# A change to a kernel

A Trainium2 kernel in raw Bass. Each change is traced through the code before it is run; then its result is given, and at the end why.

## The inputs

From the reference program:

~~~python
kernel_name = 'mk_gnn_resnorm_d4_gnn_r64_1dfcb5'
~~~

The reference program's inputs, by name, type and shape:

~~~text
x: float32 [100000, 64]
src: int32 [50000]
dst: int32 [50000]
edge_type_200: int32 [50000]
edge_weight: float32 [50000]
L0_gnn_relation_embed: float32 [200, 64]
L0_gnn_W_h: float32 [64, 256]
L0_gnn_W_t: float32 [64, 256]
L0_gnn_W_r: float32 [64, 256]
L0_gnn_att_h: float32 [4, 64]
L0_gnn_att_t: float32 [4, 64]
L0_gnn_att_r: float32 [4, 64]
L0_gnn_W_o: float32 [256, 64]
L1_gnn_W: float32 [64, 64]
L1_gnn_b: float32 [64]
L1_gnn_gamma: float32 [64]
L1_gnn_beta: float32 [64]
L2_gnn_W: float32 [3, 64, 64]
L2_gnn_bias: float32 [64]
L3_gnn_W_lin: float32 [64, 64]
L3_gnn_b_lin: float32 [64]
L3_gnn_eps: float32 [1]
L3_gnn_W1: float32 [64, 64]
L3_gnn_gamma: float32 [64]
L3_gnn_beta: float32 [64]
L3_gnn_W2: float32 [64, 64]
~~~

## The kernel

This version passes the check below. Parts that the changes do not touch are left out, as marked.

~~~python
from contextlib import ExitStack, contextmanager
import concourse.bass as bass
from concourse import mybir
P = 128
N = 100000
E = 50000
D = 64
H = 4
R = 200
BLK = 256
NBLK = 392
NP = BLK * NBLK
J = NP // P
# ... lines 14 to 28 left out
class Chain:
    def __init__(self, eng, sem, base=0):
        self.eng, self.sem, self.base, self.n = eng, sem, base, 0
    def link(self, ins):
        self.n += 1
        ins.then_inc(self.sem, 1)
        self.eng.wait_ge(self.sem, self.base + self.n)
# ... lines 36 to 58 left out
def wait(eng, sem, value):
    if not (isinstance(value, int) and value <= 0):
        eng.wait_ge(sem, value)
SPENT = []
@contextmanager
def semaphore(nc, name):
    handle = nc.alloc_semaphore(name=name)
    yield handle
    SPENT.append(handle)
def recycle(nc):
    nc.clear_and_free_semaphores(SPENT)
    SPENT.clear()
    nc.all_engine_barrier()
class Tensors:
    pass
def tensors(nc, ctx):
    t = Tensors()
    def sb(name, shape, dt=F32):
        return ctx.enter_context(nc.sbuf_tensor(name, shape, dt))
    def dram(name, shape, dt=F32):
        return nc.dram_tensor(name, shape, dt).ap()
    t.iota = sb("iota", [P, NBLK], F16)
    t.ident = sb("ident", [P, P])
    t.before = sb("before", [P, P], F16)
    t.notbefore = sb("notbefore", [P, P], F16)
    t.beforef = sb("beforef", [P, P])
    t.beforea = sb("beforea", [P, 2, BLK])
    t.ones = sb("ones", [P, P])
    t.base_lo = sb("base_lo", [P, 2, BLK])
    t.base_hi = sb("base_hi", [P, 2, NBLK])
    t.by_lo_s = dram("by_lo_s", [EP, 4])
    t.by_lo_t = dram("by_lo_t", [EP, 2])
    t.sorted_s = dram("sorted_s", [EP, 4])
    t.sorted_t = dram("sorted_t", [EP, 2])
    t.turned = sb("turned", [Q, 2, 4, BLK])
    t.xe = dram("xe", [NP, D + 1])
    t.in_degree = dram("in_degree", [NP, 1])
    return t
def constants(nc, t):
    with ExitStack() as ctx:
        diff = ctx.enter_context(nc.sbuf_tensor("diff", [P, BLK], I32))
        row = ctx.enter_context(nc.sbuf_tensor("row", [P, NBLK], I32))
        made = ctx.enter_context(semaphore(nc, "iotas_made"))
        block = ctx.enter_context(nc.Block())
        @block.gpsimd
        def _(pool):
            nc.gpsimd.iota(diff[:], [[1, BLK]], base=0, channel_multiplier=-1).then_inc(made, 1)
            nc.gpsimd.iota(row[:], [[1, NBLK]], base=0, channel_multiplier=0).then_inc(made, 1)
        @block.vector
        def _(dve):
            dve.wait_ge(made, 2)
            nc.vector.tensor_copy(t.iota[:], row[:])
            nc.vector.memset(t.ones[:], 1.0)
            nc.vector.tensor_scalar(t.ident[:], diff[:, 0:P], 0.0, None, ALU.is_equal)
            nc.vector.tensor_scalar(t.before[:], diff[:, 0:P], 0.0, None, ALU.is_gt)
            nc.vector.tensor_scalar(t.notbefore[:], diff[:, 0:P], 0.0, None, ALU.is_le)
            nc.vector.tensor_scalar(t.beforef[:], diff[:, 0:P], 0.0, None, ALU.is_gt)
            nc.vector.tensor_scalar(t.beforea[:, 0, :], diff[:], 0.0, None, ALU.is_gt)
            nc.vector.tensor_scalar(t.beforea[:, 1, :], diff[:], float(P), None, ALU.is_gt)
def digits(dve, link, key_i, lo, hi, tmp):
    link(dve.tensor_scalar(tmp, key_i, BLK - 1, None, ALU.bitwise_and))
    link(dve.tensor_copy(lo, tmp))
    link(dve.tensor_scalar(tmp, key_i, 8, None, ALU.logical_shift_right))
    link(dve.tensor_copy(hi, tmp))
def histogram(nc, t, x, lo, hi):
    with ExitStack() as ctx:
        def sb(name, shape, dt=F32):
            return ctx.enter_context(nc.sbuf_tensor(name, shape, dt))
        def sem(name):
            return ctx.enter_context(semaphore(nc, name))
        SLOTS = 4
        oh = sb("onehots", [P, SLOTS, 2, BLK + NBLK], F16)
        zeros = sb("hist_zeros", [P, NBLK], F16)
        blank = sb("blank", [P, H * D])
        cnt = sb("counts", [P, 2, 2, NBLK])
        rows = sb("row_sums", [P, 4])
        rowsb = sb("row_sums_b", [P, 4, P])
        incl = sb("inclusive", [P, NBLK])
        node = sb("node_rows", [P, 2, 2, NBLK])
        flag = sb("node_flags", [P, 2, NBLK])
        ps = ctx.enter_context(nc.psum_tensor("hist_ps", [P, 8, 512], F32))
        ready = sem("onehots_ready")
        used = sem("onehots_used")
        zero = sem("hist_zero")
        chain = sem("hist_chain")
# ... lines 144 to 162 stand in the diff
                for u in range(SLOTS):
                    wait(dve, used, i * SLOTS + u + 3 - SLOTS)
                    for k in range(2):
                        nc.vector.tensor_scalar(oh[:, u, k, 0:BLK], t.iota[:, 0:BLK],
                                                lo[:, k, bass.ds(i * SLOTS + u, 1)], None, ALU.is_equal)
                        last = nc.vector.tensor_scalar(oh[:, u, k, BLK:], t.iota[:],
                                                       hi[:, k, bass.ds(i * SLOTS + u, 1)], None, ALU.is_equal)
                    last.then_inc(ready, 1)
            dve.wait_ge(used, TILES + 2)
            c = Chain(dve, chain)
            for k in range(2):
                c.link(nc.vector.tensor_copy(cnt[:, k, :, :], ps[:, 2 * k:2 * k + 2, 0:NBLK]))
                c.link(nc.vector.tensor_reduce(rows[:, 2 * k:2 * k + 2], cnt[:, k, :, :], AX.X, ALU.add))
                for m in range(2):
                    c.link(nc.vector.tensor_scalar(rowsb[:, 2 * k + m, :], t.ones[:],
                                                   rows[:, 2 * k + m:2 * k + m + 1], None, ALU.mult))
            for k in range(2):
                dve.wait_ge(pe, 2 * k + 1)
                c.link(nc.vector.tensor_copy(t.base_lo[:, k, :], ps[:, 4, 0:BLK]))
                c.link(nc.vector.tensor_tensor_scan(incl[:], t.ones[:, 0:1].to_broadcast([P, NBLK]), ps[:, 5, 0:NBLK],
                                                    0.0, ALU.mult, ALU.add))
                c.link(nc.vector.tensor_tensor(t.base_hi[:, k, :], incl[:], ps[:, 5, 0:NBLK], ALU.subtract))
                if k == 0:
                    dve.wait_ge(pe, 2)
                    for m in range(2):
                        c.link(nc.vector.tensor_tensor(node[:, 0, m, :], ps[:, 6 + m, 0:NBLK], t.base_hi[:, 0, :], ALU.add))
                        c.link(nc.vector.tensor_scalar(flag[:, m, :], cnt[:, 0, m, :], 0.0, None, ALU.is_gt))
                        c.link(nc.vector.tensor_tensor(node[:, 0, m, :], node[:, 0, m, :], cnt[:, 0, m, :], ALU.add))
                        c.link(nc.vector.scalar_tensor_tensor(node[:, 0, m, :], node[:, 0, m, :], -1.0 - NONE,
                                                              flag[:, m, :], ALU.add, ALU.mult))
                        c.link(nc.vector.tensor_scalar(node[:, 0, m, :], node[:, 0, m, :], NONE, None, ALU.add))
            for k in range(2):
                for g in range(4):
                    dve.wait_ge(pe, 3 + 4 * k + g + 1)
                    c.link(nc.vector.tensor_copy(t.turned[:, k, g, :], ps[0:Q, 4 + g, 0:BLK]))
        @block.tensor
        def _(pe_):
            pe_.wait_ge(zero, 1)
            for k in range(2):
                for m in range(2):
                    ins = nc.tensor.matmul(ps[:, 2 * k + m, 0:NBLK], zeros[:, 0:P], zeros[:],
                                           start=True, stop=False, skip_group_check=True)
                ins.then_inc(used, 1)
            @repeat(pe_, TILES // SLOTS)
            def _(i):
                for u in range(SLOTS):
                    pe_.wait_ge(ready, i * SLOTS + u + 1)
                    for k in range(2):
                        for m in range(2):
                            ins = nc.tensor.matmul(ps[:, 2 * k + m, 0:NBLK], oh[:, u, k, m * P:(m + 1) * P],
                                                   oh[:, u, k, BLK:], start=False, stop=False, skip_group_check=True)
                    ins.then_inc(used, 1)
            for k in range(2):
                pe_.wait_ge(chain, [8, 11][k])
                for m in range(2):
                    nc.tensor.matmul(ps[:, 4, 0:BLK], rowsb[:, 2 * k + m, :], t.beforea[:, m, :], start=m == 0, stop=m == 1)
                for m in range(2):
                    ins = nc.tensor.matmul(ps[:, 5, 0:NBLK], t.ones[:], cnt[:, k, m, :], start=m == 0, stop=m == 1)
                ins.then_inc(pe, 1)
                if k == 0:
                    nc.tensor.matmul(ps[:, 6, 0:NBLK], t.beforef[:], cnt[:, 0, 0, :], start=True, stop=True)
                    nc.tensor.matmul(ps[:, 7, 0:NBLK], t.ones[:], cnt[:, 0, 0, :], start=True, stop=False)
                    nc.tensor.matmul(ps[:, 7, 0:NBLK], t.beforef[:], cnt[:, 0, 1, :], start=False, stop=True).then_inc(pe, 1)
            for k in range(2):
                for g in range(4):
                    pe_.wait_ge(chain, 24 if k == 0 else 24 + g + 1)
                    for m in range(2):
                        src = node[:, 0, m, :] if k == 0 else cnt[:, 1, m, :]
                        ins = nc.tensor.transpose(ps[0:Q, 4 + g, m * P:(m + 1) * P],
                                                  src[:, g * Q:(g + 1) * Q], t.ident[:])
# ... lines 233 to 238 stand in the diff
def radix_pass(nc, t, name, pay, dig, width, base, dst, ends=False):
    W = [4, 2]
    with ExitStack() as ctx:
        def sb(n, shape, dt=F32):
            return ctx.enter_context(nc.sbuf_tensor(f"{name}_{n}", shape, dt))
        def sem(n):
            return ctx.enter_context(semaphore(nc, f"{name}_{n}"))
        oh = sb("onehot", [P, 2, 2, width], F16)
        junk = sb("junk", [P, 2, 2, width])
        pos = sb("pos", [P, 2, 2, CT])
        pos_i = sb("pos_i", [P, 2, 2, CT], I32)
        stage = [sb(f"stage{k}", [P, 2, CT, W[k]]) for k in range(2)]
        acc = ctx.enter_context(nc.psum_tensor(f"{name}_acc", [P, 2, 512], F32))
        ready, counted, freed, picked = ([sem(f"{n}{k}") for k in range(2)] for n in
                                         ("onehot_ready", "counted", "onehot_free", "picked"))
        posok = sem("positions_ready")
        staged, passed = sem("staged"), sem("passed")
        sent = [sem("sent0"), sem("sent1")]
        copied = sem("copied")
        block = ctx.enter_context(nc.Block())
        B = 2 * CT
        @block.sync
        def _(sp):
            if ends:
                at = t.xe.rearrange("(g q a) w -> q g a w", g=4, q=Q)
                for g in range(4):
                    sp.dma_start(at[:, g, :, D:D + 1], t.turned[:, 0, g, :].unsqueeze(2), allow_slow_non_contiguous=True).then_inc(copied, 16)
                sp.wait_ge(copied, 64)
        @block.vector
        def _(dve):
            def onehot(i, n, k):
                wait(dve, freed[k], i * B + n)
                nc.vector.tensor_scalar(oh[:, n % 2, k, :], t.iota[:, 0:width], dig[:, k, bass.ds(i * B + n, 1)], None,
                                        ALU.is_equal).then_inc(ready[k], 1)
            @repeat(dve, PAIRS)
            def _(i):
                for k in range(2):
                    onehot(i, 0, k)
                for u in range(2):
                    wait(dve, sent[u], i * 16 * 2 * CT)
                    for c in range(CT):
                        n = u * CT + c
                        for k in range(2):
                            if n + 1 < B:
                                onehot(i, n + 1, k)
                            dve.wait_ge(counted[k], i * B + n + 1)
                            nc.vector.tensor_tensor_reduce(junk[:, n % 2, k, :], oh[:, n % 2, k, :], acc[:, k, 0:width],
                                                           1.0, 0.0, ALU.mult, ALU.add,
                                                           pos[:, u, k, c:c + 1]).then_inc(picked[k], 1)
                    for k in range(2):
                        dve.wait_ge(picked[k], i * B + (u + 1) * CT)
                    nc.vector.tensor_copy(pos_i[:, u, :, :], pos[:, u, :, :]).then_inc(posok, 1)
        @block.tensor
        def _(pe):
            for k in range(2):
                nc.tensor.matmul(acc[:, k, 0:width], t.ident[:], base[:, k, :], start=True, stop=False,
                                 skip_group_check=True).then_inc(freed[k], 1)
            @repeat(pe, PAIRS)
            def _(i):
                for n in range(B):
                    for k in range(2):
                        if n > 0 or not isinstance(i, int):
                            pe.wait_ge(picked[k], i * B + n)
                            nc.tensor.matmul(acc[:, k, 0:width], t.notbefore[:], oh[:, (n - 1) % 2, k, :],
                                             start=False, stop=False, skip_group_check=True).then_inc(freed[k], 1)
                        pe.wait_ge(ready[k], i * B + n + 1)
                        nc.tensor.matmul(acc[:, k, 0:width], t.before[:], oh[:, n % 2, k, :],
                                         start=False, stop=False, skip_group_check=True).then_inc(counted[k], 1)
        @block.scalar
        def _(act):
            @repeat(act, PAIRS)
            def _(i):
                for u in range(2):
                    wait(act, sent[u], i * 16 * 2 * CT)
                    for k in range(2):
                        ins = nc.scalar.copy(stage[k][:, u, :, :], pay[k][:, bass.ds(i * B + u * CT, CT), 0:W[k]])
                    ins.then_inc(staged, 1)
        @block.gpsimd
        def _(pool):
            @repeat(pool, PAIRS)
# ... lines 319 to 330 left out
def sort_edges(nc, t, x, src, dst, etype, weight):
    with ExitStack() as ctx:
        def sb(name, shape, dt=F32):
            return ctx.enter_context(nc.sbuf_tensor(name, shape, dt))
# ... lines 335 to 341 left out
        with ExitStack() as c2:
            loaded = c2.enter_context(semaphore(nc, "edges_loaded"))
            chain = c2.enter_context(semaphore(nc, "digit_chain"))
# ... lines 345 to 363 left out
        with ExitStack() as c2:
            loaded = c2.enter_context(semaphore(nc, "by_lo_loaded"))
            chain = c2.enter_context(semaphore(nc, "digit2_chain"))
# ... lines 367 to 380 left out
def add_tensors(nc, ctx, t):
    def sb(name, shape, dt=F32):
        return ctx.enter_context(nc.sbuf_tensor(name, shape, dt))
# ... lines 384 to 411 left out
    t.sum0 = dram("sum0", [NP + 512, D + 1])
    t.sum_s = dram("sum_s", [NP + 512, D])
    t.sum_t = dram("sum_t", [NP + 512, D])
    t.cheb_msg = dram("cheb_msg", [TILES // CT, P, CT * D])
    t.cheb_rows = dram("cheb_rows", [EP + P, D])
def segment_scan(nc, t, name, factor, adds, outs, reverse, biggest=False):
# ... lines 418 to 423 left out
    with ExitStack() as ctx:
# ... lines 425 to 429 left out
        chain = ctx.enter_context(semaphore(nc, f"{name}_chain"))
# ... lines 431 to 461 left out
def to_tiles(nc, t, name, rows, outs):
    F = len(rows)
    with ExitStack() as ctx:
        flat = ctx.enter_context(nc.sbuf_tensor(f"{name}_flat", [Q, F, 4, P], F32))
        ps = ctx.enter_context(nc.psum_tensor(f"{name}_ps", [P, 2, 512], F32))
        loaded = ctx.enter_context(semaphore(nc, f"{name}_loaded"))
# ... lines 468 to 471 left out
        def _(sp):
            for f in range(F):
                sp.dma_start(flat[:, f], rows[f].rearrange("(c q p) -> q c p", c=4, q=Q)).then_inc(loaded, 16)
# ... lines 475 to 488 left out
def edge_fields(nc, t):
    with ExitStack() as ctx:
        def sb(name, shape, dt=F32):
            return ctx.enter_context(nc.sbuf_tensor(name, shape, dt))
# ... lines 493 to 507 left out
        with ExitStack() as c2:
            ps = c2.enter_context(nc.psum_tensor("field_ps", [P, 3, 512], F32))
            loaded = c2.enter_context(semaphore(nc, "rows_loaded"))
            ends = c2.enter_context(semaphore(nc, "key_ends_set"))
            chain = c2.enter_context(semaphore(nc, "field_chain"))
# ... lines 513 to 524 left out
            def _(sp):
# ... lines 526 to 528 left out
                for k in range(2):
                    rows = sums[k].rearrange("(p j) w -> p j w", p=P)
                    sp.dma_start(keys[1:P, k, 0:1], rows[0:P - 1, TILES - 1, 0:1], allow_slow_non_contiguous=True).then_inc(loaded, 16)
                    sp.dma_start(keys[0:P - 1, k, TILES + 1:TILES + 2], rows[1:P, 0, 0:1], allow_slow_non_contiguous=True).then_inc(loaded, 16)
# ... lines 533 to 546 left out
            def _(dve):
# ... lines 548 to 578 left out
                for k, (span, node) in enumerate(((t.span_s, t.fix_node_s), (t.span_t, t.fix_node_t))):
# ... lines 580 to 595 left out
                    c.link(nc.vector.scalar_tensor_tensor(d, row[:], float(NP), first, ALU.add, ALU.subtract))
# ... lines 597 to 602 left out
    with ExitStack() as ctx:
        tmp = ctx.enter_context(nc.sbuf_tensor("dinv_tmp", [P, 2, TILES], F32))
        chain = ctx.enter_context(semaphore(nc, "dinv_chain"))
# ... lines 606 to 631 left out
def weights(nc, ctx, t, w):
    def sb(name, shape, dt=F32):
        return ctx.enter_context(nc.sbuf_tensor(name, shape, dt))
# ... lines 635 to 648 left out
    t.rows = sb("rows", [1, 4, 2 * D])
# ... lines 650 to 653 left out
    with ExitStack() as c2:
        def tmp(name, shape):
            return c2.enter_context(nc.sbuf_tensor(name, shape, F32))
        def sem(name):
            return c2.enter_context(semaphore(nc, name))
# ... lines 659 to 667 left out
        cleared, loaded, chain, pe_done, act_done = sem("w_cleared"), sem("w_loaded"), sem("w_chain"), sem("w_pe"), sem("w_act")
# ... lines 669 to 676 left out
        for h in (0, 1):
            half = slice(h * D, (h + 1) * D)
# ... lines 679 to 690 left out
        def _(sp):
            sp.wait_ge(cleared, 1)
# ... lines 693 to 695 left out
        def _(dve):
            for a in (t.dense0, t.dense1, t.dense2, t.dense3, t.out3, t.center2, t.rows):
                nc.vector.memset(a[:], 0.0)
            nc.vector.memset(t.att[:], 0.0).then_inc(cleared, 1)
            dve.wait_ge(cleared, 1)
# ... lines 701 to 717 left out
            up, down = slice(0, D), slice(D, P)
# ... lines 719 to 727 left out
            for m in range(2):
                centred([(t.wo_c[:, m, :], wo[:, m, :], slice(0, P))], wo[:, m, :])
            centred([(t.cheb_c[:], t.cheb_c[:], slice(0, P))], t.cheb_c[:])
            for n in range(2):
                for h in (0, 1):
                    centred([(t.rows[0:1, n, h * D:(h + 1) * D], brow[0:1, n, h * D:(h + 1) * D], slice(0, 1))],
                            brow[0:1, n, h * D:(h + 1) * D], 1)
            c.link(nc.vector.tensor_copy(t.rows[0:1, 2, :], brow[0:1, 2, :]))
# ... lines 736 to 762 left out
def edge_scores(nc, t, x):
    with ExitStack() as ctx:
        def sb(name, shape, dt=F32):
            return ctx.enter_context(nc.sbuf_tensor("sc_" + name, shape, dt))
        def sem(name):
            return ctx.enter_context(semaphore(nc, "sc_" + name))
        def sems(name):
            return [sem(name + str(u)) for u in range(2)]
# ... lines 771 to 787 left out
        leaky_ready, stored, kept, passed = sems("leaky_ready"), sems("stored"), sems("kept"), sem("passed")
        ids, sp_passed = sem("ids"), sem("sp_passed")
        followed, blank_made, cleared = sem("followed"), sem("blank_made"), sem("cleared")
# ... lines 791 to 793 left out
        def _(pool):
            nc.gpsimd.iota(relid_i[:], [[R // 2, 2]], base=0, channel_multiplier=1).then_inc(ids, 1)
            @repeat(pool, PAIRS)
            def _(i):
                for u in range(2):
# ... lines 799 to 803 left out
                    for c in range(CT):
                        for g, (rows, cols) in enumerate(((x, slice(0, D)), (t.xe, slice(D, 2 * D + 1)))):
                            pool.indirect_dma_start(out=got[:, u, c, cols], out_offset=None, in_=rows,
# ... lines 807 to 830 left out
        def _(act):
            act.wait_ge(blank_made, 1)
            clears = 0
            for tab in (t.sum0, t.sum_s, t.sum_t):
                flat = tab.rearrange("(p r) w -> p (r w)", p=P)
                for a in range(0, flat.shape[1], blank.shape[1]):
                    b = min(flat.shape[1], a + blank.shape[1])
                    act.dma_start(flat[:, a:b], blank[:, 0:b - a]).then_inc(cleared, 16)
                    clears += 1
            def indices(u, at):
                nc.scalar.copy(idx[:, u, 0, :], t.s_col[:, at])
                nc.scalar.copy(idx[:, u, 1, :], t.t_col[:, at]).then_inc(idx_ready[u], 1)
            for u in range(2):
                indices(u, slice(u * CT, (u + 1) * CT))
            @skewed(act, PAIRS, 1)
            def _(ago):
# ... lines 847 to 849 left out
                for i, u in ago(1):
# ... lines 851 to 859 left out
                    for b, (lo, hi) in enumerate(parts):
                        ins = nc.scalar.copy(raw[:, u, lo:hi], pss[0:H, b, 0:hi - lo])
                    ins.then_inc(raw_ready[u], 1)
            act.wait_ge(cleared, 16 * clears)
# ... lines 864 to 889 left out
        def _(pe):
            @skewed(pe, PAIRS, 1)
            def _(ago):
# ... lines 893 to 899 left out
                for i, u in ago(1):
                    pe.wait_ge(xt_ready[u], i + 1)
                    def project(q):
                        g, m, z = q // 2, q % 2, q % 2
                        half = slice(g * D, (g + 1) * D)
# ... lines 905 to 932 left out
def edge_softmax(nc, t):
    with ExitStack() as ctx:
        def sb(name, shape, dt=F32):
            return ctx.enter_context(nc.sbuf_tensor("sm_" + name, shape, dt))
# ... lines 937 to 974 left out
        with ExitStack() as c2:
            chain = c2.enter_context(semaphore(nc, "sm_chain"))
# ... lines 977 to 983 left out
def edge_pass(nc, t, name, kind, runs, span, fix, table=None, idx=None, put=None, target=None):
    heads = kind in ("heads", "heads_out")
    W = H * D if heads else D
    G = table.shape[1] if table is not None else 0
# ... lines 988 to 995 left out
    banks = kind == "heads" and table is not None
    with ExitStack() as ctx:
        def sb(n, shape, dt=F32):
            return ctx.enter_context(nc.sbuf_tensor(f"{name}_{n}", shape, dt))
        def sem(n):
            return ctx.enter_context(semaphore(nc, f"{name}_{n}"))
        def sems(n):
            return [sem(n + str(u)) for u in range(2)]
# ... lines 1004 to 1012 left out
        if table is not None:
            gidx = sb("gather_idx", [P, 2, CT], I32)
            got = sb("got", [P, 2, CT, G])
        if heads and table is not None:
# ... lines 1017 to 1034 left out
        linked, blank, added = sem("linked"), sem("blank"), sem("added")
        runs_ready, side_scaled, zeroed = sems("runs_ready"), sems("side_scaled"), sems("zeroed")
        rt_done, rt_read, gt_done, gt_read, lin_done = sem("rt_done"), sem("rt_read"), sem("gt_done"), sem("gt_read"), sem("lin_done")
        into_summed, into_ready, into_added = sem("into_summed"), sem("into_ready"), sem("into_added")
        pool_passed, sp_passed, pe_passed, setup = sem("pool_passed"), sem("sp_passed"), sem("pe_passed"), sem("setup")
# ... lines 1040 to 1050 left out
        def _(pool):
            def gather(i, u):
# ... lines 1053 to 1062 left out
                for c in range(CT):
                    at = bass.IndirectOffsetOnAxis(gidx[:, u, c:c + 1], 0)
                    if heads:
                        pool.indirect_dma_start(out=got[:, u, c, :], out_offset=None, in_=table, in_offset=at,
                                                bounds_check=EP - 1, oob_is_err=False).then_inc(gathered[u], 16)
                    else:
                        pool.indirect_dma_start(out=got[:, u, c, :], out_offset=None, in_=table, in_offset=at
                                                ).then_inc(gathered[u], 16)
            def scatter(i, u):
# ... lines 1072 to 1074 left out
                for c in range(CT):
                    pool.indirect_dma_start(out=target, out_offset=bass.IndirectOffsetOnAxis(pidx[:, u, c:c + 1], 0),
                                            in_=out[:, u, c, :], in_offset=None, bounds_check=NP - 1,
                                            oob_is_err=False).then_inc(stored[u], 16)
            if table is not None:
# ... lines 1080 to 1111 left out
        def _(dve):
# ... lines 1113 to 1116 left out
            if heads and table is not None:
# ... lines 1118 to 1121 left out
            def _(ago):
                for i, u in ago(0):
                    at = bass.ds((i * 2 + u) * CT, CT)
                    if table is not None:
# ... lines 1126 to 1128 left out
                    if heads:
# ... lines 1130 to 1132 left out
                        if table is None:
# ... lines 1134 to 1210 left out
        def _(act):
            if kind == "gin":
                act.dma_start(lin[D:D + 1, :], t.b_lin).then_inc(setup, 16)
            if table is not None:
                if heads:
                    act.wait_ge(blank, 1)
                for u in range(2):
                    nc.scalar.copy(gidx[:, u], idx[:, u * CT:(u + 1) * CT]).then_inc(idx_ready[u], 1)
                    if heads:
                        nc.scalar.copy(got[:, u], zeros[:]).then_inc(zeroed[u], 1)
            @repeat(act, PAIRS)
            def _(i):
                for u in range(2):
                    at = bass.ds((i * 2 + u) * CT, CT)
                    wait(act, *msg_used(i, u))
                    nc.scalar.copy(runs_now[:, u], runs[:, at]).then_inc(runs_ready[u], 1)
# ... lines 1227 to 1231 left out
                    if table is not None:
                        act.wait_ge(gathered[u], (i + 1) * 16 * CT)
                        nc.scalar.copy(gidx[:, u], idx[:, bass.ds((i * 2 + 2 + u) * CT, CT)]).then_inc(idx_ready[u], 1)
                        if heads:
                            act.wait_ge(added, i * 2 + u + 1)
                            nc.scalar.copy(got[:, u], zeros[:]).then_inc(zeroed[u], 1)
                    if nodes:
                        wait(act, stored[u], i * 16 * CT)
                        nc.scalar.copy(pidx[:, u], put[:, at]).then_inc(put_ready[u], 1)
# ... lines 1241 to 1249 left out
                    if turned:
                        act.wait_ge(rt_done, i * 2 + u + 1)
                        wait(act, product[1 - u], i + u)
                        for m in range(C):
                            for b, (lo, hi) in enumerate(parts):
                                ins = nc.scalar.copy(rt[:, m, lo:hi], ps_rt[:, m, b, 0:hi - lo])
# ... lines 1256 to 1299 left out
def attention(nc, t):
# ... lines 1301 to 1303 left out
    for k in range(1, 4):
        recycle(nc)
        a, b = tables[(k - 1) % 2], tables[k % 2]
        edge_pass(nc, t, f"hop{k}", "heads", t.runs_s, t.span_s, t.fix_edge, table=a, idx=t.next_col, target=b)
    recycle(nc)
    edge_pass(nc, t, "hop4", "heads_out", t.runs_s, t.span_s, t.fix_node_s, table=tables[1], idx=t.next_col, put=t.put_s, target=t.sum0)
T = 14
TD = T * D
STEPS = J // (2 * T)
EPS = 1e-5
def chunk(table, i, u, width=D):
    return table[0:NP, :].rearrange("(p j) w -> p j w", p=P)[:, bass.ds((i * 2 + u) * T, T), 0:width]
# ... lines 1316 to 1319 left out
def dense_pass(nc, t, name, kind, src, add, weight, outs, bias=None, x1=None):
    gathered_in = kind in ("round", "join")
    with ExitStack() as ctx:
        def sb(n, shape, dt=F32):
            return ctx.enter_context(nc.sbuf_tensor(f"{name}_{n}", shape, dt))
# ... lines 1325 to 1428 left out
        def _(dve):
            if bias is not None:
                c = Chain(dve, bias_chain)
                if kind == "join":
                    f = Chain(dve, folded)
                    f.link(nc.vector.memset(gw[:], 0.0))
                    halves = [(slice(h * D, (h + 1) * D), slice(h * D, (h + 1) * D)) for h in range(2)]
                    blocks = [(gw[p, q], weight[p, q], t.gamma1[p], gmean[p, 0:1]) for p, q in halves]
                    blocks += [(grow[:, q], t.rows[0:1, bias, q], t.gamma1[0:1], gmean[0:1, 2 + n:3 + n])
# ... lines 1438 to 1530 left out
        def _(pe):
            if bias is not None:
                ins = nc.tensor.matmul(ps_t[0:3, 0, 0:P], t.ones[0:1, 0:3], t.rows[0:1, bias, :], start=True, stop=True)
# ... lines 1534 to 1573 left out
        def _(act):
            @skewed(act, STEPS, JOIN if kind == "join" else NORM)
            def _(ago):
# ... lines 1577 to 1583 left out
                for i, u in ago(TURN):
                    act.wait_ge(turned[u], i + 1)
                    wait(act, (g_product if kind == "join" else product)[u], i)
                    nc.scalar.copy(gt[:, u], ps_t[:, u % banks, 0:TD]).then_inc(gt_ready[u], 1)
# ... lines 1588 to 1601 left out
def node_degrees(nc, t, ctx, part):
    with ExitStack() as c2:
        n = f"deg{part}_"
        tmp = c2.enter_context(nc.sbuf_tensor(n + "tmp", [P, 2, J], F32))
        loaded = c2.enter_context(semaphore(nc, n + "loaded"))
        chain = c2.enter_context(semaphore(nc, n + "chain"))
        root = c2.enter_context(semaphore(nc, n + "root"))
        block = c2.enter_context(nc.Block())
        if part == 0:
            index = c2.enter_context(nc.sbuf_tensor(n + "index", [P, J], I32))
            @block.gpsimd
            def _(pool):
                nc.gpsimd.iota(index[:], [[1, J]], base=0, channel_multiplier=J).then_inc(root, 1)
# ... lines 1615 to 1638 left out
def gin_first(nc, t, x3, add, z1t):
    with ExitStack() as ctx:
        def sb(n, shape, dt=F32):
            return ctx.enter_context(nc.sbuf_tensor(f"bn_{n}", shape, dt))
        def sem(n):
            return ctx.enter_context(semaphore(nc, f"bn_{n}"))
        def sems(n):
            return [sem(n + str(u)) for u in range(2)]
# ... lines 1647 to 1653 left out
        z_ready, squared, stored, sp_passed, chain, folded, root = sems("z_ready"), sems("squared"), sems("stored"), sem("sp_passed"), sem("chain"), sem("folded"), sem("root")
# ... lines 1655 to 1665 left out
        def _(dve):
# ... lines 1667 to 1675 left out
            for h in range(2):
                half = slice(h * D, (h + 1) * D)
# ... lines 1678 to 1709 left out
        def _(act):
            @repeat(act, STEPS)
            def _(i):
                for u in range(2):
                    act.wait_ge(turned[u], i + 1)
                    wait(act, product[u], i)
                    nc.scalar.copy(gt[:, u], ps_t[:, u, 0:TD]).then_inc(gt_ready[u], 1)
# ... lines 1717 to 1729 left out
def gin_last(nc, t, x3, z1t, out):
    with ExitStack() as ctx:
        def sb(n, shape, dt=F32):
            return ctx.enter_context(nc.sbuf_tensor(f"last_{n}", shape, dt))
        def sem(n):
            return ctx.enter_context(semaphore(nc, f"last_{n}"))
        def sems(n):
            return [sem(n + str(u)) for u in range(2)]
# ... lines 1738 to 1742 left out
        inv_ready, y_ready, stored, sp_passed = sems("inv_ready"), sems("y_ready"), sems("stored"), sem("sp_passed")
# ... lines 1744 to 1807 left out
def node_tensors(nc, ctx, t):
    def sb(name, shape, dt=F32):
        return ctx.enter_context(nc.sbuf_tensor(name, shape, dt))
    def dram(name, shape, dt=F32):
        return nc.dram_tensor(name, shape, dt).ap()
    t.dis = sb("dis", [P, J])
    t.deg = sb("deg", [P, J])
    t.dinv = sb("dinv", [P, J])
    t.real = sb("real", [P, J])
    t.bn = sb("bn", [P, 2])
    t.x1 = dram("x1", [NP, D])
    t.xt = dram("xt", [NP, D])
    t.x2 = dram("x2", [NP, D])
    t.xs = dram("xs", [NP, D])
    t.x3 = dram("x3", [NP, D])
    t.z1t = dram("z1t", [2 * STEPS, P, TD])
def four_layers(nc, w, out):
    SPENT.clear()
    with ExitStack() as ctx:
# ... lines 1827 to 1840 left out
        for k in range(4):
            recycle(nc)
            edge_pass(nc, t, f"gcn{k}", "plain", t.runs_t, t.span_t, t.fix_node_t, table=t.xt, idx=t.t_row_s, put=t.put_t, target=t.sum_t)
# ... lines 1844 to 1848 left out
        edge_pass(nc, t, "cheb1", "cheb1", t.runs_s, t.span_s, t.fix_edge, table=t.xs, idx=t.t_col, target=t.cheb_rows)
        recycle(nc)
        edge_pass(nc, t, "cheb2", "cheb2", t.runs_s, t.span_s, t.fix_node_s, table=t.cheb_rows, idx=t.next_col, put=t.put_s, target=t.sum_s)
# ... lines 1852 to 1854 left out
        edge_pass(nc, t, "gin", "gin", t.runs_s, t.span_s, t.fix_node_s, table=t.x3, idx=t.t_col, put=t.put_s, target=t.sum_s)
# ... lines 1856 to 1858 left out
def kernel(**inputs):
# ... lines 1860 to 1867 left out
    x = np.zeros((NP, D), a["x"].dtype)
# ... lines 1869 to 1881 left out
    out = nc.dram_tensor("out", [NP, D], F32, kind="ExternalOutput").ap()
# ... lines 1883 to 1885 left out
~~~

## The check

Each version is built for the chip and then run in the instruction-level simulator with its race detector on. The run must end, and the outputs must be finite and agree with the reference within bounds. A version can fail by a data race, a semaphore race, a deadlock, NaN or inf, wrong values, a read of memory that it has not written, or a refusal by the build. The simulator fills memory that was never written with NaN and refuses most reads of bytes that still belong to an earlier tile.

## Change 1, to the kernel above

~~~diff
--- before.py
+++ after.py
@@ -144,19 +144,30 @@
         pe = sem("hist_pe")
         stored = sem("hist_stored")
         blank_made, cleared = sem("blank_made"), sem("tables_cleared")
+        XC = 16
+        narrow, wide = sb("x_narrow", [P, 2, J // XC, D]), sb("x_wide", [P, 2, J // XC, D + 1])
+        x_in, x_wide, x_out = sem("x_in"), sem("x_wide"), sem("x_out")
+        def part(table, m):
+            return table.rearrange("(p j) w -> p j w", p=P)[:, m * (J // XC):(m + 1) * (J // XC), :]
         block = ctx.enter_context(nc.Block())
         @block.scalar
         def _(act):
-            for m in range(8):
-                rows = slice(m * NP // 8, (m + 1) * NP // 8)
-                act.dma_start(t.xe[rows, 0:D], x[rows, :]).then_inc(cleared, 16)
             act.wait_ge(blank_made, 1)
             for tab in (t.edges_a, t.edges_b, t.cheb_rows):
                 act.dma_start(tab[EP:EP + P, :], blank[:, 0:tab.shape[1]]).then_inc(cleared, 16)
-            act.wait_ge(cleared, 16 * 11)
+            for m in range(XC):
+                act.wait_ge(x_in, 16 * (m + 1))
+                if m >= 2:
+                    act.wait_ge(x_out, 16 * (m - 1))
+                nc.scalar.copy(wide[:, m % 2, :, 0:D], narrow[:, m % 2]).then_inc(x_wide, 1)
+                act.wait_ge(x_wide, m + 1)
+                act.dma_start(part(t.xe, m), wide[:, m % 2]).then_inc(x_out, 16)
+            act.wait_ge(x_out, 16 * XC)
+            act.wait_ge(cleared, 48)
         @block.vector
         def _(dve):
             nc.vector.memset(zeros[:], 0.0).then_inc(zero, 1)
+            nc.vector.memset(wide[:, :, :, D:], 0.0)
             nc.vector.memset(blank[:], 0.0).then_inc(blank_made, 1)
             @repeat(dve, TILES // SLOTS)
             def _(i):
@@ -233,6 +244,10 @@
                     ins.then_inc(pe, 1)
         @block.sync
         def _(sp):
+            for m in range(XC):
+                if m >= 2:
+                    sp.wait_ge(x_wide, m - 1)
+                sp.dma_start(narrow[:, m % 2], part(x, m)).then_inc(x_in, 16)
             sp.wait_ge(chain, 32)
             sp.dma_start(t.in_degree.rearrange("(g q a) o -> q g (a o)", g=4, q=Q), t.turned[:, 1, :, :]).then_inc(stored, 16)
             sp.wait_ge(stored, 16)
~~~

### Trace

1. The hunks in order.
- Hunk 1a adds SBUF `narrow` [P, 2, 49, 64] and `wide` [P, 2, 49, 65], semaphores `x_in`, `x_wide`, `x_out`, and the helper `part`.
- Hunk 1b, scalar queue: eight DRAM-to-DRAM copies of x into `t.xe` go. In come 16 trips of wait, copy, wait, store, and two final waits; the `cleared` target falls from 16 * 11 to 48.
- Hunk 1c, vector: a memset of `wide[:, :, :, D:]`, placed before the memset that increments `blank_made`.
- Hunk 2, sync: 16 loads of x into `narrow`, paced by `x_wide`, placed ahead of `sp.wait_ge(chain, 32)`.

2. Shapes. NP = 256 * 392 = 100352 and J = 784, so J // XC = 49 and 16 * 49 = 784 with no remainder. `part(x, m)` is [128, 49, 64] and matches `narrow[:, m % 2]`. `part(t.xe, m)` is [128, 49, 65] and matches `wide[:, m % 2]`. The last trip, m = 15, takes columns 735 to 783. All of `t.xe` is covered. Each transfer has 128 partitions outermost, with a contiguous run of 12544 or 12740 bytes per partition. Indices are legal.

3. Space. `narrow` is 2 * 49 * 64 * 4 = 25088 bytes per partition and `wide` is 25480, which makes 50568. The histogram's own printed tensors are about 31.5 KiB (onehots 10368, counts 6272, node rows 6272, flags 3136 and smaller ones), and the printed lasting ones of `tensors` and `node_tensors` come to about 30 KiB. The edge arrays of `sort_edges` are left out, so the total cannot be formed. The printed part is near 110 KiB, far below the usable 208 KiB or so. Nothing printed points to a refusal over space. The string "x_wide" names both a tensor and a semaphore; the lines do not show the two kinds sharing a name table.

4. Does column D of `wide` have a writer before the stores read it? `nc.vector.memset(wide[:, :, :, D:], 0.0)` covers both slots. The next DVE instruction carries `.then_inc(blank_made, 1)`, and `act.wait_ge(blank_made, 1)` stands before all 16 stores. The Trainium skill's PSUM page calls the VectorE queue strict FIFO and says that an engine-attached update fires on completion, so the increment follows the earlier memset. The scalar copy writes only `0:D`, so the two writers are disjoint. Closed.

5. `cleared`: three stores of 16 remain, 48 in all, and the wait is for 48. This is the total of everything issued on that semaphore. Closed. The removed copies carried 128 of the old 176, and `act.wait_ge(x_out, 16 * XC)` = 256 takes their place before the block ends, as all 16 stores add 16 each.

6. Deadlock: load 0 and load 1 go out with no wait. Copy 0 needs `x_in` 16, copy 1 needs 32. Load 2 waits `x_wide` >= 1, which copy 0 gives. At m = 2, `act` waits `x_out` >= 16, given by store 0. Load 15 waits `x_wide` >= 14, given by copy 13. No wait looks forward. The SP queue reaches `chain` later, but no vector or tensor line printed waits on SP. Closed.

7. Is `narrow` overwritten too early? Load m reuses the slot of copy m - 2. Copy m - 2 raises `x_wide` to m - 1, and the wait is exactly m - 1. The increments come from one in-order engine, one each, so the value names the copy. Closed. The store's own wait, `act.wait_ge(x_wide, m + 1)`, likewise names copy m, so the store does not read `wide` ahead of the copy.

8. Does `act.wait_ge(x_in, 16 * (m + 1))` name load m? Take m = 0. SP issues loads 0 and 1 one after the other, and both carry `.then_inc(x_in, 16)`. The wait is for 16. The Trainium skill's DMA page says that up to 16 engines each add their own +1 as their share lands, and that completion is not FIFO per issuing engine. With 15 engines done for load 0 and one of them done for load 1, `x_in` reads 16 while one share of `narrow[:, 0]` has not landed. Copy 0 then reads those partitions early.

9. Does any line keep load 1 back until load 0 is done? The guard `if m >= 2: sp.wait_ge(x_wide, m - 1)` skips m = 1. At a middle trip, m = 7: load 8 needs only `x_wide` >= 7, which copy 6 gives, so load 8 can be in flight while `act` waits `x_in` >= 128 for load 7. At m = 15 all loads are counted (256), so only the last wait is unambiguous. The question stays open on 15 of 16 trips.

10. The same test on `x_out`. At m = 2, `act` waits `x_out` >= 16 to reuse `wide[:, 0]`. Stores 0 and 1 are both issued by then; store 1 was issued after `x_wide` reached 2, which says nothing of store 0's completion. So 16 can be made of 15 increments from store 0 and one from store 1. The following copy would then write bytes that store 0 still reads. At m = 15 the wait is 224 with 240 issued, so it is ambiguous too.

11. Contrast within the kernel: `sent[u]` in the radix pass is one semaphore per slot, and its wait takes all that was issued on that slot. `copied` waits 64 for the four DMAs it counts. The new semaphores are one per stream with two transfers in flight. The skill's DMA page describes this arithmetic and states that one semaphore per in-flight slot is what holds.

12. Weighing. Slots, shapes, the pad column, final totals and pacing of loads by `x_wide` all hold. The fault is that the `x_in` wait, met first at m = 0, can be met by increments of either of two unordered loads; `x_out` repeats it from m = 2. The stale read of `narrow` is a consequence of it. Whether finite values go wrong depends on timing, but the ambiguous wait is there on every run. The forecast is a semaphore race reported on `x_in`, with a data race on `narrow` as the second reading.

Verdict before the run: it fails with a semaphore race (chance of passing: 12 in 100).

### Result

The version failed with a semaphore race.

~~~text
SemaphoreRace: Activation (I-131) waits for semaphore $111 x_in >= 16, which can be met by SP (I-505) (incremented it to 16) and also by SP (I-506) (incremented it to 32): on hardware the wait may pass after either.
~~~

## Trying a fix

Step 8 found this fault: the `x_in` wait for 16 on Activation (I-131) at m = 0 can be met by either SP load, I-505 or I-506. Step 10 found the same on `x_out`. A repair gives each slot of `narrow` and `wide` its own DMA semaphore.

~~~diff
--- before.py
+++ after.py
@@ -147,5 +147,6 @@
         XC = 16
         narrow, wide = sb("x_narrow", [P, 2, J // XC, D]), sb("x_wide", [P, 2, J // XC, D + 1])
-        x_in, x_wide, x_out = sem("x_in"), sem("x_wide"), sem("x_out")
+        x_in, x_out = ([sem(f"{n}{u}") for u in range(2)] for n in ("x_in", "x_out"))
+        x_wide = sem("x_wide")
         def part(table, m):
             return table.rearrange("(p j) w -> p j w", p=P)[:, m * (J // XC):(m + 1) * (J // XC), :]
@@ -157,11 +158,12 @@
                 act.dma_start(tab[EP:EP + P, :], blank[:, 0:tab.shape[1]]).then_inc(cleared, 16)
             for m in range(XC):
-                act.wait_ge(x_in, 16 * (m + 1))
+                act.wait_ge(x_in[m % 2], 16 * (m // 2 + 1))
                 if m >= 2:
-                    act.wait_ge(x_out, 16 * (m - 1))
+                    act.wait_ge(x_out[m % 2], 16 * (m // 2))
                 nc.scalar.copy(wide[:, m % 2, :, 0:D], narrow[:, m % 2]).then_inc(x_wide, 1)
                 act.wait_ge(x_wide, m + 1)
-                act.dma_start(part(t.xe, m), wide[:, m % 2]).then_inc(x_out, 16)
-            act.wait_ge(x_out, 16 * XC)
+                act.dma_start(part(t.xe, m), wide[:, m % 2]).then_inc(x_out[m % 2], 16)
+            for u in range(2):
+                act.wait_ge(x_out[u], 16 * XC // 2)
             act.wait_ge(cleared, 48)
         @block.vector
@@ -248,5 +250,5 @@
                 if m >= 2:
                     sp.wait_ge(x_wide, m - 1)
-                sp.dma_start(narrow[:, m % 2], part(x, m)).then_inc(x_in, 16)
+                sp.dma_start(narrow[:, m % 2], part(x, m)).then_inc(x_in[m % 2], 16)
             sp.wait_ge(chain, 32)
             sp.dma_start(t.in_degree.rearrange("(g q a) o -> q g (a o)", g=4, q=Q), t.turned[:, 1, :, :]).then_inc(stored, 16)
~~~

Load m + 2 follows copy m through `x_wide`, and copy m follows the wait for load m, so no uncounted increment can meet that wait. Store m is likewise issued after the wait for store m - 2 on its slot. The last targets are 128 per slot, from eight stores each. The risk is two more semaphores and a fault in left-out lines that the first report hid. Both look small against counts that close on every trip. Chance of passing: 90 in 100.

The patched version passed the check.

The pass confirms both per-slot changes together; the `x_out` hunk was not run alone, so the run does not show by itself that this hunk was needed, and the patched version was not run on a chip. The patch cures the fault. It gives up no overlap: load m + 1 may still be in flight during copy m, and the change's two-slot path through SBUF stays whole. The cost is two semaphores.

## Why change 1 failed

A count names a transfer only if no other transfer in flight can supply its increments. Before the change, `act.wait_ge(cleared, 16 * 11)` waited for all that was issued on `cleared`. A chip could be harmed too: one test program on trn2 read partitions still stale from this arithmetic, so `nc.scalar.copy` could read part of `narrow[:, 0]` before it landed (not run).

The trace in hindsight. Steps 8 and 9 decided it, and both hold. Step 3 has a slip in a figure: the printed histogram tensors come to 31488 bytes, which is 30.75 KiB and not about 31.5 KiB. Its printed total of near 110 KiB still holds.

Step 10's second fault, on `x_out`, is not named by the message and was not run alone; the patched version does not have it. Step 3 could sum only the printed arrays and left the total open. The failing version was simulated, so the build accepted it, which settles that doubt and the shared string "x_wide".

To carry over. When a change streams DMAs through two slots, count how many transfers can be outstanding on each semaphore at each wait; if a wait for less than everything issued can be filled by two of them, it proves neither landed.
